# Attention phase: reordered tensor-engine slots, three score banks with one shared with the denominator, and reciprocals in four column parts

A Trainium2 kernel in raw Bass, reviewed for correctness before it was run.

## The reference

~~~python
import numpy as np
import jax
import jax.numpy as jnp
def _softmax(x, axis=-1):
    return jax.nn.softmax(x, axis=axis)
def _gelu(x):
    return jax.nn.gelu(x, approximate=True)
def _silu(x):
    return jax.nn.silu(x)
def _sigmoid(x):
    return jax.nn.sigmoid(x)
def _layernorm(x, axis=-1, eps=1e-05):
    m = jnp.mean(x, axis=axis, keepdims=True)
    v = jnp.var(x, axis=axis, keepdims=True)
    return (x - m) / jnp.sqrt(v + eps)
def _scatter_add(tgt, idx, src, axis=0):
    return tgt.at[idx].add(src)
def _segment_sum(src, seg, n):
    return jax.ops.segment_sum(src, seg, n)
kernel_name = 'mk_xattn_seq_d1_seqx_r4_8f010a'
def setup_inputs(seed: int=0):
    np.random.seed(seed)
    _w = jnp.asarray
    def _rec_inputs():
        import jax
        import jax.numpy as jnp
        _rk = jax.random.key(seed)
        x = -0.0003929 + 0.9999 * jax.random.normal(jax.random.fold_in(_rk, 1), (4, 512, 1024), jnp.float32)
        _lenS = 512 - jax.random.randint(jax.random.fold_in(_rk, 7), (4,), 0, max(1, 512 // 4) + 1, jnp.int32)
        _lenS2 = 1601 - jax.random.randint(jax.random.fold_in(_rk, 8), (4,), 0, max(1, 1601 // 4) + 1, jnp.int32)
        _ctx_4096P = jax.random.normal(jax.random.fold_in(_rk, 11), (4, 16, 1024), jnp.float32)
        _ctx_4096c = jax.random.dirichlet(jax.random.fold_in(_rk, 511), 0.3 * jnp.ones((16,), jnp.float32), (4, 1601))
        _ctx_4096t = jnp.einsum('bsk,bkd->bsd', _ctx_4096c, _ctx_4096P)
        _ctx_4096t = _ctx_4096t * jax.lax.rsqrt(jnp.mean(jnp.square(_ctx_4096t)) + 1e-12) * 0.953939
        ctx_4096 = 2.81802e-05 + 1.00001 * (_ctx_4096t + 0.3 * jax.random.normal(jax.random.fold_in(_rk, 611), (4, 1601, 1024), jnp.float32))
        return (x, ctx_4096)
    x, ctx_4096 = _rec_inputs()
    def _L0_xattn_setup():
        import jax, jax.numpy as jnp
        import numpy as np
        H = 1024
        NH = 32
        NKV = 8
        HD = H // NH
        R = 16
        SCALING = 32.0 / 16.0
        def _lora_linear(x, W, A, B):
            return x @ W + SCALING * (x @ A @ B)
        key = jax.random.key(seed)
        ks = jax.random.split(key, 16)
        d = {'hidden_states': jax.random.normal(ks[0], (4, 256, H), jnp.float32), 'traces': jax.random.normal(ks[1], (4, 256, H), jnp.float32), 'Wq': jax.random.normal(ks[2], (H, H), jnp.float32) * 0.02, 'Aq': jax.random.normal(ks[3], (H, R), jnp.float32) * 0.02, 'Bq': jax.random.normal(ks[4], (R, H), jnp.float32) * 0.02, 'Wk': jax.random.normal(ks[5], (H, NKV * HD), jnp.float32) * 0.02, 'Ak': jax.random.normal(ks[6], (H, R), jnp.float32) * 0.02, 'Bk': jax.random.normal(ks[7], (R, NKV * HD), jnp.float32) * 0.02, 'Wv': jax.random.normal(ks[8], (H, NKV * HD), jnp.float32) * 0.02, 'Av': jax.random.normal(ks[9], (H, R), jnp.float32) * 0.02, 'Bv': jax.random.normal(ks[10], (R, NKV * HD), jnp.float32) * 0.02, 'Wo': jax.random.normal(ks[11], (H, H), jnp.float32) * 0.02, 'Ao': jax.random.normal(ks[12], (H, R), jnp.float32) * 0.02, 'Bo': jax.random.normal(ks[13], (R, H), jnp.float32) * 0.02}
        return d
    _L0_xattn_all = _L0_xattn_setup()
    _L0_xattn_in = {k: v for k, v in _L0_xattn_all.items() if k in ('Wq', 'Aq', 'Bq', 'Wk', 'Ak', 'Bk', 'Wv', 'Av', 'Bv', 'Wo', 'Ao', 'Bo')}
    del _L0_xattn_all
    return {'x': x, 'ctx_4096': ctx_4096, 'L0_xattn_Wq': _L0_xattn_in['Wq'], 'L0_xattn_Aq': _L0_xattn_in['Aq'], 'L0_xattn_Bq': _L0_xattn_in['Bq'], 'L0_xattn_Wk': _L0_xattn_in['Wk'], 'L0_xattn_Ak': _L0_xattn_in['Ak'], 'L0_xattn_Bk': _L0_xattn_in['Bk'], 'L0_xattn_Wv': _L0_xattn_in['Wv'], 'L0_xattn_Av': _L0_xattn_in['Av'], 'L0_xattn_Bv': _L0_xattn_in['Bv'], 'L0_xattn_Wo': _L0_xattn_in['Wo'], 'L0_xattn_Ao': _L0_xattn_in['Ao'], 'L0_xattn_Bo': _L0_xattn_in['Bo']}
def reference(x, ctx_4096, L0_xattn_Wq, L0_xattn_Aq, L0_xattn_Bq, L0_xattn_Wk, L0_xattn_Ak, L0_xattn_Bk, L0_xattn_Wv, L0_xattn_Av, L0_xattn_Bv, L0_xattn_Wo, L0_xattn_Ao, L0_xattn_Bo):
    import jax
    import jax.numpy as jnp
    def _L0_xattn_ref(hidden_states, traces, Wq, Aq, Bq, Wk, Ak, Bk, Wv, Av, Bv, Wo, Ao, Bo):
        import jax, jax.numpy as jnp
        import numpy as np
        H = 1024
        NH = 32
        NKV = 8
        HD = H // NH
        R = 16
        SCALING = 32.0 / 16.0
        def _lora_linear(x, W, A, B):
            return x @ W + SCALING * (x @ A @ B)
        bsz, q_len, _ = hidden_states.shape
        t_len = traces.shape[1]
        groups = NH // NKV
        q = _lora_linear(hidden_states, Wq, Aq, Bq).reshape(bsz, q_len, NH, HD)
        q = jnp.transpose(q, (0, 2, 1, 3))
        k = _lora_linear(traces, Wk, Ak, Bk).reshape(bsz, t_len, NKV, HD)
        v = _lora_linear(traces, Wv, Av, Bv).reshape(bsz, t_len, NKV, HD)
        k = jnp.transpose(k, (0, 2, 1, 3))
        v = jnp.transpose(v, (0, 2, 1, 3))
        k = jnp.repeat(k, groups, axis=1)
        v = jnp.repeat(v, groups, axis=1)
        scores = jnp.einsum('bhqd,bhtd->bhqt', q, k) / jnp.sqrt(jnp.asarray(HD, q.dtype))
        attn = jax.nn.softmax(scores, axis=-1)
        context = jnp.einsum('bhqt,bhtd->bhqd', attn, v)
        context = jnp.transpose(context, (0, 2, 1, 3)).reshape(bsz, q_len, H)
        out = _lora_linear(context, Wo, Ao, Bo)
        return hidden_states + out
    x = _L0_xattn_ref(x, ctx_4096, L0_xattn_Wq, L0_xattn_Aq, L0_xattn_Bq, L0_xattn_Wk, L0_xattn_Ak, L0_xattn_Bk, L0_xattn_Wv, L0_xattn_Av, L0_xattn_Bv, L0_xattn_Wo, L0_xattn_Ao, L0_xattn_Bo)
    return x
_drawn_inputs = setup_inputs
def setup_inputs(seed=0):
    import zlib
    import numpy as np
    out = dict(_drawn_inputs(seed))
    spreads = {}
    factors = {'L0_xattn_Aq': 8.0, 'L0_xattn_Bq': 8.0, 'L0_xattn_Ak': 8.0, 'L0_xattn_Bk': 8.0}
    for name, (base, spread) in spreads.items():
        noise = np.random.default_rng([zlib.crc32(name.encode()), seed]).standard_normal(out[name].shape)
        drawn = base * np.exp(spread * noise) if base else spread * noise
        out[name] = jnp.asarray(drawn.astype(out[name].dtype))
    for name, factor in factors.items():
        out[name] = (out[name] * factor).astype(out[name].dtype)
    return out
~~~

## The kernel before

This version passed the check below.

~~~python
from contextlib import ExitStack
import numpy as np
import concourse.bass as bass
from concourse import mybir
F32 = mybir.dt.float32
F32R = mybir.dt.float32r
ALU = mybir.AluOpType
ACT = mybir.ActivationFunctionType
AX = mybir.AxisListType
B, Q, T, H = 4, 512, 1601, 1024
NH, NKV, R = 32, 8, 16
HD = H // NH
KV = NKV * HD
GH = NH // NKV
NG = B * NKV
LORA_SCALE = 2.0
P = 128
KT = H // P
NT = -(-T // P)
TP = NT * P
TL = T - (NT - 1) * P
BANK = 512
SCALE = float(HD) ** -0.5
TERMS = ((0, 0), (0, 1), (1, 0))
def fold_weights(nc, ctx, name, cols, pairs, done_sem):
    at = ctx.enter_context(nc.sbuf_tensor(f"{name}_at", [R, len(pairs), H], F32))
    lb = ctx.enter_context(nc.sbuf_tensor(f"{name}_lb", [R, cols], F32))
    raw = ctx.enter_context(nc.sbuf_tensor(f"{name}_raw", [P, KT, cols], F32))
    parts = ctx.enter_context(nc.sbuf_tensor(f"{name}_parts", [P, KT, 2, cols], F32R))
    lora_loaded = ctx.enter_context(nc.semaphore(f"{name}_lora_loaded"))
    tile_loaded = [ctx.enter_context(nc.semaphore(f"{name}_tile_loaded{k}")) for k in range(KT)]
    ab_ready = ctx.enter_context(nc.semaphore(f"{name}_ab_ready"))
    summed = ctx.enter_context(nc.semaphore(f"{name}_summed"))
    hi_done = ctx.enter_context(nc.semaphore(f"{name}_hi_done"))
    units = [(k, c) for k in range(KT) for c in range(0, cols, BANK)]
    def load(sp):
        for j, (a, b, w, c0) in enumerate(pairs):
            sp.dma_start(at[:, j, :], a).then_inc(lora_loaded, 16)
            sp.dma_start(lb[:, c0:c0 + b.shape[1]], b).then_inc(lora_loaded, 16)
        for k in range(KT):
            for a, b, w, c0 in pairs:
                sp.dma_start(raw[:, k, c0:c0 + b.shape[1]], w[k * P:(k + 1) * P, :]).then_inc(tile_loaded[k], 16)
    def products(pe, banks):
        pe.wait_ge(lora_loaded, 32 * len(pairs))
        for u, (k, c) in enumerate(units):
            if u >= len(banks):
                pe.wait_ge(summed, u - len(banks) + 1)
            for j, (_, b, _, c0) in enumerate(pairs):
                lo, hi = max(c, c0), min(c + BANK, c0 + b.shape[1])
                if lo < hi:
                    last = nc.tensor.matmul(banks[u % len(banks)][:, lo - c:hi - c], at[:, j, k * P:(k + 1) * P],
                                            lb[:, lo:hi], start=True, stop=True)
            last.then_inc(ab_ready, 1)
    def high_parts(act):
        for u, (k, c) in enumerate(units):
            act.wait_ge(summed, u + 1)
            nc.scalar.activation(parts[:, k, 0, c:c + BANK], raw[:, k, c:c + BANK], ACT.Copy).then_inc(hi_done, 1)
    def sums_and_low_parts(dve, banks):
        def low(u):
            k, c = units[u]
            dve.wait_ge(hi_done, u + 1)
            nc.vector.tensor_tensor(parts[:, k, 1, c:c + BANK], raw[:, k, c:c + BANK],
                                    parts[:, k, 0, c:c + BANK].bitcast(F32), ALU.subtract).then_inc(done_sem, 1)
        for u, (k, c) in enumerate(units):
            dve.wait_ge(tile_loaded[k], 16 * len(pairs))
            dve.wait_ge(ab_ready, u + 1)
            nc.vector.scalar_tensor_tensor(out=raw[:, k, c:c + BANK], in0=banks[u % len(banks)][:, :],
                                           scalar=LORA_SCALE, in1=raw[:, k, c:c + BANK],
                                           op0=ALU.mult, op1=ALU.add).then_inc(summed, 1)
            if u >= 1:
                low(u - 1)
        low(len(units) - 1)
    return parts, len(units), load, products, high_parts, sums_and_low_parts
def keys_and_values(nc, ctxT, wk, ak, bk, wv, av, bv, k_scr, v_scr):
    NC = -(-TP // BANK)
    assert NC % 2 == 0
    ends = [-(-NT * (c + 1) // NC) for c in range(NC)]
    starts = [0] + ends[:-1]
    widths = [(e - a) * P for a, e in zip(starts, ends)]
    MK = KV // P
    with ExitStack() as ctx:
        sb = lambda n, s, d: ctx.enter_context(nc.sbuf_tensor(n, s, d))
        sem = lambda n: ctx.enter_context(nc.semaphore(n))
        w_done = sem("wkv_done")
        w, w_units, w_load, w_products, w_high, w_low = fold_weights(
            nc, ctx, "wkv", 2 * KV, [(ak, bk, wk, 0), (av, bv, wv, KV)], w_done)
        raw = [sb(f"ctx_raw{i}", [P, KT, BANK], F32) for i in range(2)]
        parts = [sb(f"ctx_parts{i}", [P, 2, KT, BANK], F32R) for i in range(2)]
        k_out = [sb(f"k_out{i}", [P, 2, BANK], F32R) for i in range(MK)]
        v_out = sb("v_out", [P, NKV, NT, HD], F32)
        banks = [ctx.enter_context(nc.psum_tensor(f"kv_bank{i}", [P, BANK], F32)) for i in range(8)]
        k_bank, v_bank = banks[0:4], banks[4:8]
        ctx_loaded = [sem(f"ctx_loaded{i}") for i in range(2)]
        ctx_hi, ctx_lo = sem("ctx_hi"), sem("ctx_lo")
        k_ready, k_hi, k_lo = sem("k_ready"), sem("k_hi"), sem("k_lo")
        v_ready, v_hi, v_copied = sem("v_ready"), sem("v_hi"), sem("v_copied")
        k_stored, v_stored = [sem(f"k_stored{i}") for i in range(MK)], sem("v_stored")
        block = ctx.enter_context(nc.Block())
        def by_head(columns):
            return columns.rearrange("p (g d) -> p g d", g=NKV)
        def v_tiles_before(b, c):
            return b * NT + (ends[c - 2] + NT if c >= 2 else ends[c - 2])
        @block.sync
        def _(sp):
            def load(b, c):
                sp.wait_ge(ctx_lo, b * NC + c - 1 + NC)
                sp.dma_start(raw[c % 2][:, :, 0:widths[c]],
                             ctxT[bass.ds(b, 1), :, starts[c] * P:ends[c] * P].rearrange(
                                 "o (k p) t -> (o p) k t", p=P)).then_inc(ctx_loaded[c % 2], 16)
            def batch(b, last):
                for c in range(NC):
                    if c + 1 < NC:
                        load(b, c + 1)
                    elif not last:
                        load(b + 1, 0)
                    for m in range(MK):
                        sp.wait_ge(k_lo, b * (NC * MK) + c * MK + m + 1 + 4)
                        sp.dma_start(k_scr[bass.ds(b * KV + m * P, P), :, starts[c] * P:ends[c] * P],
                                     k_out[m][:, :, 0:widths[c]].bitcast(F32)).then_inc(k_stored[m], 16)
                sp.wait_ge(v_copied, (b + 2) * NT)
                sp.dma_start(v_scr[bass.ds(b * NKV, NKV), :, :].rearrange("g p f -> p g f"),
                             v_out[:, :, :, :].rearrange("p g t d -> p g (t d)")).then_inc(v_stored, 16)
            w_load(sp)
            load(0, 0)
            with sp.Fori(0, B - 1) as b:
                batch(b, False)
            batch(B - 1, True)
            for m in range(MK):
                sp.wait_ge(k_stored[m], (B * NC + 1) * 16)
            sp.wait_ge(v_stored, (B + 1) * 16)
        @block.scalar
        def _(act):
            def split(b, c):
                n = widths[c]
                act.wait_ge(ctx_loaded[c % 2], (b * (NC // 2) + c // 2 + 1) * 16)
                act.wait_ge(v_ready, v_tiles_before(b, c))
                nc.scalar.activation(parts[c % 2][:, 0, :, 0:n], raw[c % 2][:, :, 0:n], ACT.Copy).then_inc(ctx_hi, 1)
            def batch(b, last):
                for c in range(NC):
                    n = widths[c]
                    for m in range(MK):
                        u = b * (NC * MK) + c * MK + m
                        act.wait_ge(k_ready, u + 1)
                        act.wait_ge(k_stored[m], (b * NC + c + 1) * 16)
                        nc.scalar.activation(k_out[m][:, 0, 0:n], k_bank[(c * MK + m) % 4][:, 0:n],
                                             ACT.Copy).then_inc(k_hi, 1)
                    if c + 1 < NC:
                        split(b, c + 1)
                    elif not last:
                        split(b + 1, 0)
                    for t in range(starts[c], ends[c]):
                        act.wait_ge(v_ready, b * NT + t + 1 + NT)
                        if t == 0:
                            act.wait_ge(v_stored, (b + 1) * 16)
                        nc.scalar.activation(v_out[:, :, t, :], by_head(v_bank[t % 4][:, 0:KV]),
                                             ACT.Copy).then_inc(v_hi, 1)
            act.sem_inc(v_stored, 16)
            for m in range(MK):
                act.sem_inc(k_stored[m], 16)
            w_high(act)
            split(0, 0)
            with act.Fori(0, B - 1) as b:
                batch(b, False)
            batch(B - 1, True)
        @block.vector
        def _(dve):
            def split(b, c):
                n = widths[c]
                dve.wait_ge(ctx_hi, b * NC + c + 1)
                nc.vector.tensor_tensor(parts[c % 2][:, 1, :, 0:n], raw[c % 2][:, :, 0:n],
                                        parts[c % 2][:, 0, :, 0:n].bitcast(F32), ALU.subtract).then_inc(ctx_lo, 1)
            def batch(b, last):
                for c in range(NC):
                    n = widths[c]
                    for m in range(MK):
                        u = b * (NC * MK) + c * MK + m
                        dve.wait_ge(k_hi, u + 1)
                        nc.vector.tensor_tensor(k_out[m][:, 1, 0:n], k_bank[(c * MK + m) % 4][:, 0:n],
                                                k_out[m][:, 0, 0:n].bitcast(F32), ALU.subtract).then_inc(k_lo, 1)
                    if c + 1 < NC:
                        split(b, c + 1)
                    elif not last:
                        split(b + 1, 0)
                    for t in range(starts[c], ends[c]):
                        dve.wait_ge(v_hi, b * NT + t + 1)
                        nc.vector.tensor_tensor(v_out[:, :, t, :], by_head(v_bank[t % 4][:, KV:2 * KV]),
                                                v_out[:, :, t, :], ALU.add).then_inc(v_copied, 1)
            dve.sem_inc(v_copied, NT)
            dve.sem_inc(ctx_lo, NC)
            dve.sem_inc(k_lo, 4)
            w_low(dve, banks)
            split(0, 0)
            with dve.Fori(0, B - 1) as b:
                batch(b, False)
            batch(B - 1, True)
        @block.tensor
        def _(pe):
            pe.sem_inc(v_ready, NT)
            w_products(pe, banks)
            pe.wait_ge(w_done, w_units)
            with pe.Fori(0, B) as b:
                for c in range(NC):
                    n = widths[c]
                    x = parts[c % 2]
                    pe.wait_ge(ctx_lo, b * NC + c + 1 + NC)
                    for m in range(MK):
                        u = b * (NC * MK) + c * MK + m
                        pe.wait_ge(k_lo, u + 1)
                        for i, (k, (wp, xp)) in enumerate((k, t) for k in range(KT) for t in TERMS):
                            last = nc.tensor.matmul(k_bank[(c * MK + m) % 4][:, 0:n], w[:, k, wp, m * P:(m + 1) * P],
                                                    x[:, xp, k, 0:n], start=i == 0, stop=i == KT * len(TERMS) - 1)
                        last.then_inc(k_ready, 1)
                    for t in range(starts[c], ends[c]):
                        t0 = (t - starts[c]) * P
                        used = t - 4 + NT if t >= 4 else (NT - 1 - (NT - 1 - t) % 4)
                        pe.wait_ge(v_copied, b * NT + used + 1)
                        for k in range(KT):
                            nc.tensor.matmul(v_bank[t % 4][:, :], x[:, 0, k, t0:t0 + P], w[:, k, :, KV:2 * KV],
                                             start=k == 0, stop=k == KT - 1)
                            last = nc.tensor.matmul(v_bank[t % 4][:, 0:KV], x[:, 1, k, t0:t0 + P],
                                                    w[:, k, 0, KV:2 * KV], start=False, stop=k == KT - 1,
                                                    skip_group_check=True)
                        last.then_inc(v_ready, 1)
def queries(nc, xT, wq, aq, bq, q_scr):
    MQ = H // P
    with ExitStack() as ctx:
        sb = lambda n, s, d: ctx.enter_context(nc.sbuf_tensor(n, s, d))
        sem = lambda n: ctx.enter_context(nc.semaphore(n))
        w_done = sem("wq_done")
        w, w_units, w_load, w_products, w_high, w_low = fold_weights(nc, ctx, "wq", H, [(aq, bq, wq, 0)], w_done)
        raw = sb("x_raw", [P, KT, Q], F32)
        parts = [sb(f"x_parts{i}", [P, 2, KT, Q], F32R) for i in range(2)]
        q_out = [sb(f"q_out{i}", [P, 2, Q], F32R) for i in range(2)]
        banks = [ctx.enter_context(nc.psum_tensor(f"q_bank{i}", [P, Q], F32)) for i in range(MQ)]
        x_loaded, x_hi, x_lo = sem("x_loaded"), sem("x_hi"), sem("x_lo")
        q_ready, q_hi, q_lo = sem("q_ready"), sem("q_hi"), sem("q_lo")
        q_stored = [sem(f"q_stored{i}") for i in range(2)]
        block = ctx.enter_context(nc.Block())
        def evacuations(bb, half):
            return [((bb * 2 + half) * MQ + m, m, m % 2, (bb * 2 + half) * (MQ // 2) + m // 2) for m in range(MQ)]
        @block.sync
        def _(sp):
            def load(b):
                if not (isinstance(b, int) and b == 0):
                    sp.wait_ge(x_lo, b)
                sp.dma_start(raw[:, :, :], xT[bass.ds(b, 1), :, :].rearrange(
                    "o (k p) t -> (o p) k t", p=P)).then_inc(x_loaded, 16)
            def batch(b, more):
                if more:
                    load(b + 2)
                for m in range(MQ):
                    sp.wait_ge(q_lo, b * MQ + m + 1 + MQ)
                    sp.dma_start(q_scr[bass.ds(b * H + m * P, P), :, :],
                                 q_out[m % 2][:, :, :].bitcast(F32)).then_inc(q_stored[m % 2], 16)
            w_load(sp)
            load(0)
            load(1)
            with sp.Fori(0, B - 2) as b:
                batch(b, True)
            batch(B - 2, False)
            batch(B - 1, False)
            for s in range(2):
                sp.wait_ge(q_stored[s], (B * (MQ // 2) + 1) * 16)
        @block.scalar
        def _(act):
            for s in range(2):
                act.sem_inc(q_stored[s], 16)
            w_high(act)
            def split(bb, half):
                act.wait_ge(x_loaded, (bb * 2 + half + 1) * 16)
                act.wait_ge(q_ready, (bb * 2 + half + 1) * MQ)
                nc.scalar.activation(parts[half][:, 0], raw[:, :, :], ACT.Copy).then_inc(x_hi, 1)
            def batch(bb, half):
                for u, m, s, stores in evacuations(bb, half):
                    act.wait_ge(q_ready, u + 1 + 2 * MQ)
                    act.wait_ge(q_stored[s], (stores + 1) * 16)
                    nc.scalar.activation(q_out[s][:, 0, :], banks[m][:, :], ACT.Copy).then_inc(q_hi, 1)
            split(0, 0)
            with act.Fori(0, B // 2 - 1) as bb:
                split(bb, 1)
                batch(bb, 0)
                split(bb + 1, 0)
                batch(bb, 1)
            split(B // 2 - 1, 1)
            batch(B // 2 - 1, 0)
            batch(B // 2 - 1, 1)
        @block.vector
        def _(dve):
            dve.sem_inc(q_lo, MQ)
            w_low(dve, banks)
            def split(bb, half):
                dve.wait_ge(x_hi, bb * 2 + half + 1)
                nc.vector.tensor_tensor(parts[half][:, 1], raw[:, :, :], parts[half][:, 0].bitcast(F32),
                                        ALU.subtract).then_inc(x_lo, 1)
            def batch(bb, half):
                for u, m, s, _ in evacuations(bb, half):
                    dve.wait_ge(q_hi, u + 1)
                    nc.vector.tensor_tensor(q_out[s][:, 1, :], banks[m][:, :], q_out[s][:, 0, :].bitcast(F32),
                                            ALU.subtract).then_inc(q_lo, 1)
            split(0, 0)
            with dve.Fori(0, B // 2 - 1) as bb:
                split(bb, 1)
                batch(bb, 0)
                split(bb + 1, 0)
                batch(bb, 1)
            split(B // 2 - 1, 1)
            batch(B // 2 - 1, 0)
            batch(B // 2 - 1, 1)
        @block.tensor
        def _(pe):
            pe.sem_inc(q_ready, 2 * MQ)
            w_products(pe, banks)
            pe.wait_ge(w_done, w_units)
            with pe.Fori(0, B // 2) as bb:
                for half in range(2):
                    pe.wait_ge(x_lo, bb * 2 + half + 1)
                    for u, m, _, _ in evacuations(bb, half):
                        pe.wait_ge(q_lo, u + 1)
                        for i, (k, (wp, xp)) in enumerate((k, t) for k in range(KT) for t in TERMS):
                            last = nc.tensor.matmul(banks[m][:, :], w[:, k, wp, m * P:(m + 1) * P],
                                                    parts[half][:, xp, k, :], start=i == 0,
                                                    stop=i == KT * len(TERMS) - 1)
                        last.then_inc(q_ready, 1)
def attention(nc, k_scr, v_scr, q_scr, a_scr):
    S3 = 3 * HD
    QT = Q // P
    UNITS = GH * QT
    CH = 402
    NCH = 4
    assert CH % 2 == 0 and T <= NCH * CH <= TP
    PAIRS = UNITS * NCH // 2
    NS = 3
    HEAD = 3
    BUSY, CALM, FULL = (1, 1, 1, 1), (1, 1, 0, 0), (1, 1, 1, 0)
    PLAN = [BUSY, BUSY, BUSY, CALM, FULL, CALM, CALM, FULL, BUSY, CALM, CALM] + [(0, 0, 0, 0)] * 2
    BEFORE = [sum(map(sum, PLAN[:t])) for t in range(NT + 1)]
    assert len(PLAN) == NT and BEFORE[NT] == PAIRS
    RUNS = ((0, 1, 2, 3), (4, 5, 6, 7), (8, 9, 10))
    ADDS = sum(len(r) - 1 for r in RUNS)
    ADDED_AT = {t: sum(len(x) - 1 for x in RUNS[:j]) + max(i, 1) for j, r in enumerate(RUNS) for i, t in enumerate(r)}
    BLOCKS = (("run", 0, 8), ("run", 1, 12), ("tile", 11, NT), ("tile", 12, NT + 1), ("run", 2, NT + 2))
    BLOCK_OF = {(kind, x): i + 1 for i, (kind, x, _) in enumerate(BLOCKS)}
    TILES = GH * NT
    SB = len(BLOCKS)
    BODY = 3
    assert SB == 5 and all(t in ADDED_AT or ("tile", t) in BLOCK_OF for t in range(NT))
    PE_LOOPS = (NG - 2) // BODY
    SP_LOOPS = (NG - NS) // BODY
    with ExitStack() as ctx:
        sb = lambda n, s, d: ctx.enter_context(nc.sbuf_tensor(n, s, d))
        ps = lambda n, s: ctx.enter_context(nc.psum_tensor(n, s, F32))
        sem = lambda n: ctx.enter_context(nc.semaphore(n))
        k_stack = [sb(f"k_stack{i}", [S3 + 1, TP], F32R) for i in range(NS)]
        q_stack = [sb(f"q_stack{i}", [S3 + 1, GH * Q], F32R) for i in range(NS)]
        values = [sb(f"values{i}", [P, NT * HD], F32) for i in range(NS)]
        ones = sb("ones", [P, HD], F32)
        probs = [sb(f"probs{t}", [P, GH * Q], F32) for t in range(NT)]
        run_sum = [sb(f"run_sum{i}", [P, GH * Q], F32) for i in range(len(RUNS))]
        part_max = sb("part_max", [P, UNITS, 2], F32)
        neg_max = sb("neg_max", [P, HD], F32R)
        neg_max_t = sb("neg_max_t", [P, HD], F32)
        context, denom = sb("context", [P, Q], F32), sb("denom", [P, Q], F32)
        recip, attn = sb("recip", [P, Q], F32), sb("attn", [P, Q], F32)
        attn_parts = sb("attn_parts", [P, 2, Q], F32R)
        first = ps("first", [P, NCH, BANK])
        second = [ps(f"second{i}", [P, BANK]) for i in range(2)]
        context_ps, denom_ps = ps("context_ps", [P, Q]), ps("denom_ps", [P, Q])
        consts_ready = sem("consts_ready")
        stacked = [sem(f"stacked{i}") for i in range(NS)]
        first_ready, first_read = sem("first_ready"), sem("first_read")
        neg_ready, neg_turned, neg_stacked = sem("neg_ready"), sem("neg_turned"), sem("neg_stacked")
        second_ready, exp_done = sem("second_ready"), sem("exp_done")
        context_done, denom_done = sem("context_done"), sem("denom_done")
        added = sem("added")
        context_copied, denom_copied = sem("context_copied"), sem("denom_copied")
        recip_done, attn_done, hi_done, lo_done = sem("recip_done"), sem("attn_done"), sem("a_hi_done"), sem("a_lo_done")
        attn_stored = sem("attn_stored")
        block = ctx.enter_context(nc.Block())
        LOADS = 7
        def exps(n, t):
            return n * TILES + (t + 1) * GH + 2
        def pairs_of(slots):
            return [q for t in slots for q in range(BEFORE[t], BEFORE[t + 1])]
        @block.sync
        def _(sp):
            def load(n, s):
                kr = k_scr[bass.ds(n * HD, HD), :, :]
                qr = q_scr[bass.ds(n * P, P), :, :].rearrange("(h d) c q -> d c h q", d=HD)
                for r, part in enumerate((0, 0, 1)):
                    sp.dma_start(k_stack[s][r * HD:(r + 1) * HD, :].bitcast(F32), kr[:, part, :]).then_inc(stacked[s], 16)
                for r, part in enumerate((0, 1, 0)):
                    sp.dma_start(q_stack[s][r * HD:(r + 1) * HD, :].bitcast(F32).rearrange("d (h q) -> d h q", h=GH),
                                 qr[:, part]).then_inc(stacked[s], 16)
            def load_values(n, s):
                sp.dma_start(values[s][:, :], v_scr[bass.ds(n, 1), :, :].rearrange("o p f -> (o p) f")).then_inc(stacked[s], 16)
            def stack_max(n, s):
                sp.wait_ge(neg_turned, n + 1)
                row = q_stack[s][S3:S3 + 1, :].bitcast(F32).rearrange("o (u i c) -> o i u c", i=P // HD, c=HD)
                for i in range(P // HD):
                    sp.dma_start(row[:, i], neg_max_t[i * HD:i * HD + UNITS, :]).then_inc(neg_stacked, 16)
            def store(n):
                sp.wait_ge(lo_done, n + 2)
                sp.dma_start(a_scr[bass.ds(n, 1), :, :, :].rearrange("o p c q -> (o p) c q"),
                             attn_parts[:, :, :].bitcast(F32)).then_inc(attn_stored, 16)
            def group(n, s):
                known = isinstance(n, int)
                if not (known and n + 1 >= NG):
                    stack_max(n + 1, (s + 1) % NS)
                if not (known and n + NS >= NG):
                    sp.wait_ge(second_ready, (n + 1) * TILES)
                    load(n + NS, s)
                    sp.wait_ge(context_done, (n + 2) * NT)
                    load_values(n + NS, s)
                if not (known and n == 0):
                    store(n - 1)
            for n in range(NS):
                load(n, n)
                load_values(n, n)
            stack_max(0, 0)
            for n in range(BODY):
                group(n, n)
            with sp.Fori(1, SP_LOOPS) as i:
                for s in range(BODY):
                    group(i * BODY + s, s)
            for n in range(SP_LOOPS * BODY, NG):
                group(n, n % NS)
            store(NG - 1)
            sp.wait_ge(attn_stored, (NG + 1) * 16)
        @block.gpsimd
        def _(pool):
            def add_runs(n):
                count = 0
                for j, run in enumerate(RUNS):
                    pool.wait_ge(denom_done, n * SB + BLOCK_OF["run", j])
                    for i in range(1, len(run)):
                        pool.wait_ge(exp_done, exps(n, run[i]))
                        if i > 1:
                            pool.wait_ge(added, (n + 1) * ADDS + count)
                        nc.gpsimd.tensor_tensor(run_sum[j][:, :], (probs[run[0]] if i == 1 else run_sum[j])[:, :],
                                                probs[run[i]][:, :], ALU.add).then_inc(added, 1)
                        count += 1
            def low_part(n):
                pool.wait_ge(hi_done, n + 1)
                nc.gpsimd.tensor_tensor(attn_parts[:, 1, :], attn[:, :], attn_parts[:, 0, :].bitcast(F32),
                                        ALU.subtract).then_inc(lo_done, 1)
            pool.sem_inc(added, ADDS)
            add_runs(0)
            with pool.Fori(1, NG) as n:
                add_runs(n)
                low_part(n - 1)
            low_part(NG - 1)
        @block.scalar
        def _(act):
            act.sem_inc(exp_done, 2)
            def tile(n, t):
                rows = P if t < NT - 1 else TL
                act.wait_ge(context_done, n * NT + t + 1)
                if t in ADDED_AT:
                    act.wait_ge(added, n * ADDS + ADDED_AT[t])
                else:
                    act.wait_ge(denom_done, n * SB + BLOCK_OF["tile", t])
                for h in range(GH):
                    act.wait_ge(second_ready, n * TILES + t * GH + h + 1)
                    nc.scalar.activation(probs[t][0:rows, h * Q:(h + 1) * Q], second[h % 2][0:rows, :], ACT.Exp,
                                         scale=SCALE).then_inc(exp_done, 1)
            def copy_context(n):
                act.wait_ge(context_done, (n + 2) * NT)
                act.wait_ge(attn_done, n + 1)
                nc.scalar.activation(context[:, :], context_ps[:, :], ACT.Copy).then_inc(context_copied, 1)
            def copy_denom(n):
                act.wait_ge(denom_done, (n + 2) * SB)
                nc.scalar.activation(denom[:, :], denom_ps[:, :], ACT.Copy).then_inc(denom_copied, 1)
            for t in range(HEAD):
                tile(0, t)
            with act.Fori(0, NG - 1) as n:
                for t in range(HEAD, NT):
                    tile(n, t)
                tile(n + 1, 0)
                copy_context(n)
                for t in range(1, HEAD):
                    tile(n + 1, t)
                copy_denom(n)
            for t in range(HEAD, NT):
                tile(NG - 1, t)
            copy_context(NG - 1)
            copy_denom(NG - 1)
        @block.vector
        def _(dve):
            dve.sem_inc(attn_done, 1)
            dve.sem_inc(lo_done, 1)
            dve.sem_inc(attn_stored, 16)
            nc.vector.memset(ones[:, :], 1.0).then_inc(consts_ready, 1)
            nc.vector.memset(neg_max[:, :].bitcast(F32), 0.0).then_inc(consts_ready, 1)
            for s in range(NS):
                nc.vector.memset(k_stack[s][S3:S3 + 1, :].bitcast(F32), 1.0).then_inc(consts_ready, 1)
            def read_pairs(n, slots):
                for q in pairs_of(slots):
                    dve.wait_ge(first_ready, n * PAIRS + q + 1)
                    half = q % 2
                    nc.vector.tensor_reduce(part_max[:, q // 2, half:half + 1], first[:, 2 * half:2 * half + 2, 0:CH],
                                            AX.XY, ALU.max).then_inc(first_read, 1)
            def finish_max(n):
                dve.wait_ge(first_read, (n + 1) * PAIRS)
                nc.vector.tensor_reduce(neg_max[:, 0:UNITS], part_max[:, :, :], AX.X, ALU.max,
                                        negate=True).then_inc(neg_ready, 1)
                dve.wait_ge(neg_ready, n + 1)
                if not (isinstance(n, int) and n == 0):
                    dve.wait_ge(neg_stacked, n * (P // HD) * 16)
                nc.vector.transpose(neg_max_t[:, :], neg_max[:, :].bitcast(F32)).then_inc(neg_turned, 1)
            def divide(n):
                dve.wait_ge(denom_copied, n + 1)
                nc.vector.reciprocal(recip[:, :], denom[:, :]).then_inc(recip_done, 1)
                dve.wait_ge(recip_done, n + 1)
                dve.wait_ge(context_copied, n + 1)
                dve.wait_ge(lo_done, n + 1)
                nc.vector.tensor_tensor(attn[:, :], context[:, :], recip[:, :], ALU.mult).then_inc(attn_done, 1)
                dve.wait_ge(attn_done, n + 2)
                dve.wait_ge(attn_stored, (n + 1) * 16)
                nc.vector.tensor_copy(attn_parts[:, 0, :], attn[:, :]).then_inc(hi_done, 1)
            dve.wait_ge(consts_ready, 2 + NS)
            read_pairs(0, range(NT))
            finish_max(0)
            read_pairs(1, range(NT))
            finish_max(1)
            read_pairs(2, range(HEAD))
            with dve.Fori(1, NG - 2) as n:
                read_pairs(n + 1, range(HEAD, NT))
                finish_max(n + 1)
                divide(n - 1)
                read_pairs(n + 2, range(HEAD))
            read_pairs(NG - 1, range(HEAD, NT))
            finish_max(NG - 1)
            for n in range(NG - 3, NG):
                divide(n)
        @block.tensor
        def _(pe):
            pe.sem_inc(context_done, NT)
            pe.sem_inc(denom_done, SB)
            def first_scores(n, s, slot, step, load=None):
                q0 = BEFORE[slot] + sum(PLAN[slot][:step])
                for q in range(q0, q0 + PLAN[slot][step]):
                    u, half = divmod(q, 2)
                    if q == 0:
                        pe.wait_ge(stacked[s], load * (LOADS * 16))
                    if not (isinstance(n, int) and n * PAIRS + q < 2):
                        pe.wait_ge(first_read, n * PAIRS + q - 1)
                    for c in (2 * half, 2 * half + 1):
                        last = nc.tensor.matmul(first[:, c, 0:CH], q_stack[s][0:S3, u * P:(u + 1) * P],
                                                k_stack[s][0:S3, c * CH:(c + 1) * CH], start=True, stop=True)
                    last.then_inc(first_ready, 1)
            def second_scores(n, s, t, heads):
                rows = P if t < NT - 1 else TL
                for h in heads:
                    pe.wait_ge(exp_done, n * TILES + t * GH + h + 1)
                    nc.tensor.matmul(second[h % 2][0:rows, :], k_stack[s][:, t * P:t * P + rows],
                                     q_stack[s][:, h * Q:(h + 1) * Q], start=True, stop=True).then_inc(second_ready, 1)
            def context_tile(n, s, t):
                rows = P if t < NT - 1 else TL
                pe.wait_ge(exp_done, exps(n, t))
                if t == 0 and not (isinstance(n, int) and n == 0):
                    pe.wait_ge(context_copied, n)
                for h in range(GH):
                    last = nc.tensor.matmul(context_ps[h * HD:(h + 1) * HD, :], values[s][0:rows, t * HD:(t + 1) * HD],
                                            probs[t][0:rows, h * Q:(h + 1) * Q], start=t == 0, stop=t == NT - 1)
                last.then_inc(context_done, 1)
            def denom_product(source, rows, start, stop):
                for h in range(GH):
                    last = nc.tensor.matmul(denom_ps[h * HD:(h + 1) * HD, :], ones[0:rows, :],
                                            source[0:rows, h * Q:(h + 1) * Q], start=start, stop=stop)
                last.then_inc(denom_done, 1)
            def denominators(n, i):
                kind, x, _ = BLOCKS[i]
                if kind == "run":
                    source, rows = run_sum[x], P
                    pe.wait_ge(added, (n + 1) * ADDS + ADDED_AT[RUNS[x][-1]])
                else:
                    source, rows = probs[x], P if x < NT - 1 else TL
                    pe.wait_ge(exp_done, exps(n, x))
                if i == 0 and not (isinstance(n, int) and n == 0):
                    pe.wait_ge(denom_copied, n)
                for h in range(GH):
                    last = nc.tensor.matmul(denom_ps[h * HD:(h + 1) * HD, :], ones[0:rows, :],
                                            source[0:rows, h * Q:(h + 1) * Q], start=i == 0, stop=i == SB - 1)
                last.then_inc(denom_done, 1)
            def stacked_max(n):
                pe.wait_ge(neg_stacked, (n + 1) * (P // HD) * 16)
            def slot(n, s, t, before=None, ahead=True, load=None):
                nxt = (s + 1) % NS
                if t == 0:
                    stacked_max(n)
                second_scores(n, s, t, (0, 1))
                if ahead:
                    first_scores(n + 1, nxt, t, 0, load)
                if t >= 1:
                    context_tile(n, s, t - 1)
                elif before is not None:
                    context_tile(before, (s - 1) % NS, NT - 1)
                if ahead:
                    first_scores(n + 1, nxt, t, 1, load)
                second_scores(n, s, t, (2, 3))
                if ahead:
                    first_scores(n + 1, nxt, t, 2, load)
                for i, (_, _, at) in enumerate(BLOCKS):
                    if at == t:
                        denominators(n, i)
                    elif at == t + NT and before is not None:
                        denominators(before, i)
                if ahead:
                    first_scores(n + 1, nxt, t, 3, load)
            def group(i, s, ahead):
                n = i * BODY + s
                for t in range(HEAD, NT):
                    slot(n, s, t, ahead=ahead >= 1)
                if ahead >= 1:
                    for t in range(HEAD):
                        slot(n + 1, (s + 1) % NS, t, before=n, ahead=ahead >= 2, load=i + (s + 2) // NS + 1)
                else:
                    context_tile(n, s, NT - 1)
                    for j, (_, _, at) in enumerate(BLOCKS):
                        if at >= NT:
                            denominators(n, j)
            pe.wait_ge(consts_ready, 2 + NS)
            for t in range(NT):
                for step in range(4):
                    first_scores(0, 0, t, step, 1)
            for t in range(HEAD):
                slot(0, 0, t, load=1)
            with pe.Fori(0, PE_LOOPS) as i:
                for s in range(BODY):
                    group(i, s, 2)
            for n in range(PE_LOOPS * BODY, NG):
                group(n // BODY, n % BODY, NG - 1 - n)
def output(nc, a_scr, wo, ao, bo, x, out):
    QT, NN = Q // P, H // BANK
    UN = QT * NN
    with ExitStack() as ctx:
        sb = lambda n, s, d: ctx.enter_context(nc.sbuf_tensor(n, s, d))
        sem = lambda n: ctx.enter_context(nc.semaphore(n))
        w_done = sem("wo_done")
        w, w_units, w_load, w_products, w_high, w_low = fold_weights(nc, ctx, "wo", H, [(ao, bo, wo, 0)], w_done)
        parts = [sb(f"a_parts{i}", [P, NKV, 2 * Q], F32R) for i in range(2)]
        res = sb("res", [P, QT, H], F32)
        banks = [ctx.enter_context(nc.psum_tensor(f"o_bank{i}", [P, BANK], F32)) for i in range(UN)]
        a_loaded = [sem(f"a_loaded{i}") for i in range(2)]
        x_loaded, o_ready, o_added, o_stored = sem("res_loaded"), sem("o_ready"), sem("o_added"), sem("o_stored")
        block = ctx.enter_context(nc.Block())
        @block.sync
        def _(sp):
            w_load(sp)
            with sp.Fori(0, B // 2) as bb:
                for half in range(2):
                    b = bb * 2 + half
                    sp.wait_ge(o_ready, (b + 1) * UN)
                    sp.dma_start(parts[half][:, :, :].bitcast(F32), a_scr[bass.ds(b * NKV, NKV), :, :, :].rearrange(
                        "g p c q -> p g (c q)")).then_inc(a_loaded[half], 16)
        @block.scalar
        def _(act):
            act.sem_inc(o_stored, 16)
            w_high(act)
            with act.Fori(0, B) as b:
                act.wait_ge(o_stored, (b + 1) * 16)
                act.dma_start(res[:, :, :], x[bass.ds(b, 1), :, :].rearrange(
                    "o (t p) n -> (o p) t n", p=P)).then_inc(x_loaded, 16)
                act.wait_ge(o_added, (b + 2) * UN)
                act.dma_start(out[bass.ds(b, 1), :, :].rearrange("o (t p) n -> (o p) t n", p=P),
                              res[:, :, :]).then_inc(o_stored, 16)
            act.wait_ge(o_stored, (B + 1) * 16)
        @block.vector
        def _(dve):
            dve.sem_inc(o_added, UN)
            w_low(dve, banks)
            with dve.Fori(0, B) as b:
                dve.wait_ge(x_loaded, (b + 1) * 16)
                for u in range(UN):
                    qt, nn = divmod(u, NN)
                    dve.wait_ge(o_ready, (b + 2) * UN + u + 1)
                    r = res[:, qt, nn * BANK:(nn + 1) * BANK]
                    nc.vector.tensor_tensor(r, banks[u][:, :], r, ALU.add).then_inc(o_added, 1)
        @block.tensor
        def _(pe):
            pe.sem_inc(o_ready, 2 * UN)
            w_products(pe, banks)
            pe.wait_ge(w_done, w_units)
            with pe.Fori(0, B // 2) as bb:
                for half in range(2):
                    b = bb * 2 + half
                    pe.wait_ge(a_loaded[half], (bb + 1) * 16)
                    for u in range(UN):
                        qt, nn = divmod(u, NN)
                        pe.wait_ge(o_added, b * UN + u + 1)
                        for i, (k, (xp, wp)) in enumerate((k, t) for k in range(KT) for t in TERMS):
                            q0 = xp * Q + qt * P
                            last = nc.tensor.matmul(banks[u][:, :], parts[half][:, k, q0:q0 + P],
                                                    w[:, k, wp, nn * BANK:(nn + 1) * BANK], start=i == 0,
                                                    stop=i == KT * len(TERMS) - 1)
                        last.then_inc(o_ready, 1)
def build(nc, xT, x, ctxT, wq, aq, bq, wk, ak, bk, wv, av, bv, wo, ao, bo, out):
    k_scr = nc.dram_tensor("k_scr", (B * KV, 2, TP), F32).ap()
    v_scr = nc.dram_tensor("v_scr", (NG, P, NT * HD), F32).ap()
    q_scr = nc.dram_tensor("q_scr", (B * H, 2, Q), F32).ap()
    a_scr = nc.dram_tensor("a_scr", (NG, P, 2, Q), F32).ap()
    keys_and_values(nc, ctxT, wk, ak, bk, wv, av, bv, k_scr, v_scr)
    queries(nc, xT, wq, aq, bq, q_scr)
    attention(nc, k_scr, v_scr, q_scr, a_scr)
    output(nc, a_scr, wo, ao, bo, x, out)
def kernel(**inputs):
    import concourse.bacc as bacc
    from concourse.bass_utils import run_bass_kernel_spmd
    g = {k.replace("L0_xattn_", ""): np.asarray(v) for k, v in inputs.items()}
    ctx = g["ctx_4096"]
    arrays = {
        "xT": g["x"].transpose(0, 2, 1),
        "x": g["x"],
        "ctxT": np.pad(ctx, ((0, 0), (0, TP - T), (0, 0)), mode="edge").transpose(0, 2, 1),
    }
    for s in "qkvo":
        arrays[f"W{s}"], arrays[f"A{s}T"], arrays[f"B{s}"] = g[f"W{s}"], g[f"A{s}"].T, g[f"B{s}"]
    arrays = {f"in_{k}": np.ascontiguousarray(v) for k, v in arrays.items()}
    nc = bacc.Bacc("TRN2", target_bir_lowering=False, num_devices=1)
    args = [nc.dram_tensor(k, v.shape, mybir.dt.from_np(v.dtype), kind="ExternalInput").ap() for k, v in arrays.items()]
    out = nc.dram_tensor("out", (B, Q, H), F32, kind="ExternalOutput").ap()
    build(nc, *args, out)
    return run_bass_kernel_spmd(nc, [arrays], core_ids=[0]).results[0]["out"]
~~~

## The change

The change gives the exponentials a third PSUM score bank by letting `second[2]` double as `denom_ps`. All denominator products of a group move into the first five slots of the next group, and the bank returns to score tiles once the scalar engine has copied the sums out. Each slot's tensor-engine work is now spelled as a string of steps in `ORDER`. The vector engine computes the reciprocal in four column parts between its max reductions, so that no long operation holds up the first scores.

~~~diff
--- before.py
+++ after.py
@@ -329,22 +329,26 @@
     NCH = 4
     assert CH % 2 == 0 and T <= NCH * CH <= TP
     PAIRS = UNITS * NCH // 2
     NS = 3
-    HEAD = 3
-    BUSY, CALM, FULL = (1, 1, 1, 1), (1, 1, 0, 0), (1, 1, 1, 0)
-    PLAN = [BUSY, BUSY, BUSY, CALM, FULL, CALM, CALM, FULL, BUSY, CALM, CALM] + [(0, 0, 0, 0)] * 2
-    BEFORE = [sum(map(sum, PLAN[:t])) for t in range(NT + 1)]
-    assert len(PLAN) == NT and BEFORE[NT] == PAIRS
+    HEAD = 5
+    BUSY, CALM, LATE = "01CP23PDPP", "01C23PP", "01C23"
+    ORDER = ["CPDP0P1P23"] + [BUSY] * (HEAD - 1) + [CALM] * 6 + [LATE] * 2
+    BEFORE = [sum(o.count("P") for o in ORDER[:t]) for t in range(NT + 1)]
+    assert len(ORDER) == NT and BEFORE[NT] == PAIRS
+    RECIP_SLOTS = (6, 8, 10)
+    RECIPS = len(RECIP_SLOTS) + 1
+    BANK_OF = [j % 2 if j < HEAD * GH else (j - HEAD * GH) % 3 for j in range(GH * NT)]
     RUNS = ((0, 1, 2, 3), (4, 5, 6, 7), (8, 9, 10))
     ADDS = sum(len(r) - 1 for r in RUNS)
     ADDED_AT = {t: sum(len(x) - 1 for x in RUNS[:j]) + max(i, 1) for j, r in enumerate(RUNS) for i, t in enumerate(r)}
-    BLOCKS = (("run", 0, 8), ("run", 1, 12), ("tile", 11, NT), ("tile", 12, NT + 1), ("run", 2, NT + 2))
+    BLOCKS = (("run", 0, NT), ("run", 1, NT + 1), ("tile", 11, NT + 2), ("tile", 12, NT + 3), ("run", 2, NT + 4))
     BLOCK_OF = {(kind, x): i + 1 for i, (kind, x, _) in enumerate(BLOCKS)}
     TILES = GH * NT
     SB = len(BLOCKS)
     BODY = 3
-    assert SB == 5 and all(t in ADDED_AT or ("tile", t) in BLOCK_OF for t in range(NT))
+    assert all("D" in ORDER[at % NT] for _, _, at in BLOCKS)
+    assert all(t in ADDED_AT or ("tile", t) in BLOCK_OF for t in range(NT))
     PE_LOOPS = (NG - 2) // BODY
     SP_LOOPS = (NG - NS) // BODY
     with ExitStack() as ctx:
         sb = lambda n, s, d: ctx.enter_context(nc.sbuf_tensor(n, s, d))
@@ -362,10 +366,10 @@
         context, denom = sb("context", [P, Q], F32), sb("denom", [P, Q], F32)
         recip, attn = sb("recip", [P, Q], F32), sb("attn", [P, Q], F32)
         attn_parts = sb("attn_parts", [P, 2, Q], F32R)
         first = ps("first", [P, NCH, BANK])
-        second = [ps(f"second{i}", [P, BANK]) for i in range(2)]
-        context_ps, denom_ps = ps("context_ps", [P, Q]), ps("denom_ps", [P, Q])
+        second = [ps(f"second{i}", [P, BANK]) for i in range(3)]
+        context_ps, denom_ps = ps("context_ps", [P, Q]), second[2]
         consts_ready = sem("consts_ready")
         stacked = [sem(f"stacked{i}") for i in range(NS)]
         first_ready, first_read = sem("first_ready"), sem("first_read")
         neg_ready, neg_turned, neg_stacked = sem("neg_ready"), sem("neg_turned"), sem("neg_stacked")
@@ -460,10 +464,10 @@
                 else:
                     act.wait_ge(denom_done, n * SB + BLOCK_OF["tile", t])
                 for h in range(GH):
                     act.wait_ge(second_ready, n * TILES + t * GH + h + 1)
-                    nc.scalar.activation(probs[t][0:rows, h * Q:(h + 1) * Q], second[h % 2][0:rows, :], ACT.Exp,
-                                         scale=SCALE).then_inc(exp_done, 1)
+                    nc.scalar.activation(probs[t][0:rows, h * Q:(h + 1) * Q], second[BANK_OF[t * GH + h]][0:rows, :],
+                                         ACT.Exp, scale=SCALE).then_inc(exp_done, 1)
             def copy_context(n):
                 act.wait_ge(context_done, (n + 2) * NT)
                 act.wait_ge(attn_done, n + 1)
                 nc.scalar.activation(context[:, :], context_ps[:, :], ACT.Copy).then_inc(context_copied, 1)
@@ -506,55 +510,70 @@
                 dve.wait_ge(neg_ready, n + 1)
                 if not (isinstance(n, int) and n == 0):
                     dve.wait_ge(neg_stacked, n * (P // HD) * 16)
                 nc.vector.transpose(neg_max_t[:, :], neg_max[:, :].bitcast(F32)).then_inc(neg_turned, 1)
+            def reciprocals(n, part):
+                cols = slice(part * Q // RECIPS, (part + 1) * Q // RECIPS)
+                dve.wait_ge(denom_copied, n + 1)
+                nc.vector.reciprocal(recip[:, cols], denom[:, cols]).then_inc(recip_done, 1)
             def divide(n):
-                dve.wait_ge(denom_copied, n + 1)
-                nc.vector.reciprocal(recip[:, :], denom[:, :]).then_inc(recip_done, 1)
-                dve.wait_ge(recip_done, n + 1)
+                dve.wait_ge(recip_done, (n + 1) * RECIPS)
                 dve.wait_ge(context_copied, n + 1)
                 dve.wait_ge(lo_done, n + 1)
                 nc.vector.tensor_tensor(attn[:, :], context[:, :], recip[:, :], ALU.mult).then_inc(attn_done, 1)
                 dve.wait_ge(attn_done, n + 2)
                 dve.wait_ge(attn_stored, (n + 1) * 16)
                 nc.vector.tensor_copy(attn_parts[:, 0, :], attn[:, :]).then_inc(hi_done, 1)
+            def middle(n, divided=True):
+                for t in range(HEAD, NT):
+                    read_pairs(n + 1, (t,))
+                    if divided and t in RECIP_SLOTS:
+                        reciprocals(n - 1, RECIP_SLOTS.index(t))
+                finish_max(n + 1)
+                if divided:
+                    reciprocals(n - 1, RECIPS - 1)
+                    divide(n - 1)
             dve.wait_ge(consts_ready, 2 + NS)
             read_pairs(0, range(NT))
             finish_max(0)
-            read_pairs(1, range(NT))
-            finish_max(1)
+            read_pairs(1, range(HEAD))
+            middle(0, divided=False)
             read_pairs(2, range(HEAD))
             with dve.Fori(1, NG - 2) as n:
-                read_pairs(n + 1, range(HEAD, NT))
-                finish_max(n + 1)
-                divide(n - 1)
+                middle(n)
                 read_pairs(n + 2, range(HEAD))
-            read_pairs(NG - 1, range(HEAD, NT))
-            finish_max(NG - 1)
-            for n in range(NG - 3, NG):
+            middle(NG - 2)
+            for n in (NG - 2, NG - 1):
+                for part in range(RECIPS):
+                    reciprocals(n, part)
                 divide(n)
         @block.tensor
         def _(pe):
             pe.sem_inc(context_done, NT)
             pe.sem_inc(denom_done, SB)
-            def first_scores(n, s, slot, step, load=None):
-                q0 = BEFORE[slot] + sum(PLAN[slot][:step])
-                for q in range(q0, q0 + PLAN[slot][step]):
-                    u, half = divmod(q, 2)
-                    if q == 0:
-                        pe.wait_ge(stacked[s], load * (LOADS * 16))
-                    if not (isinstance(n, int) and n * PAIRS + q < 2):
-                        pe.wait_ge(first_read, n * PAIRS + q - 1)
-                    for c in (2 * half, 2 * half + 1):
-                        last = nc.tensor.matmul(first[:, c, 0:CH], q_stack[s][0:S3, u * P:(u + 1) * P],
-                                                k_stack[s][0:S3, c * CH:(c + 1) * CH], start=True, stop=True)
-                    last.then_inc(first_ready, 1)
-            def second_scores(n, s, t, heads):
+            def first_scores(n, s, q, load=None):
+                u, half = divmod(q, 2)
+                if q == 0:
+                    pe.wait_ge(stacked[s], load * (LOADS * 16))
+                if not (isinstance(n, int) and n * PAIRS + q < 2):
+                    pe.wait_ge(first_read, n * PAIRS + q - 1)
+                for c in (2 * half, 2 * half + 1):
+                    last = nc.tensor.matmul(first[:, c, 0:CH], q_stack[s][0:S3, u * P:(u + 1) * P],
+                                            k_stack[s][0:S3, c * CH:(c + 1) * CH], start=True, stop=True)
+                last.then_inc(first_ready, 1)
+            def second_scores(n, s, t, h):
                 rows = P if t < NT - 1 else TL
-                for h in heads:
-                    pe.wait_ge(exp_done, n * TILES + t * GH + h + 1)
-                    nc.tensor.matmul(second[h % 2][0:rows, :], k_stack[s][:, t * P:t * P + rows],
-                                     q_stack[s][:, h * Q:(h + 1) * Q], start=True, stop=True).then_inc(second_ready, 1)
+                if t == 0 and h == 0:
+                    pe.wait_ge(neg_stacked, (n + 1) * (P // HD) * 16)
+                j = t * GH + h
+                if j > HEAD * GH and BANK_OF[j] == 2 and 2 not in BANK_OF[HEAD * GH:j]:
+                    if not (isinstance(n, int) and n == 0):
+                        pe.wait_ge(denom_copied, n)
+                else:
+                    user = max(i for i in range(-2, j) if BANK_OF[i] == BANK_OF[j])
+                    pe.wait_ge(exp_done, n * TILES + user + 1 + 2)
+                nc.tensor.matmul(second[BANK_OF[j]][0:rows, :], k_stack[s][:, t * P:t * P + rows],
+                                 q_stack[s][:, h * Q:(h + 1) * Q], start=True, stop=True).then_inc(second_ready, 1)
             def context_tile(n, s, t):
                 rows = P if t < NT - 1 else TL
                 pe.wait_ge(exp_done, exps(n, t))
                 if t == 0 and not (isinstance(n, int) and n == 0):
@@ -575,39 +594,35 @@
                     pe.wait_ge(added, (n + 1) * ADDS + ADDED_AT[RUNS[x][-1]])
                 else:
                     source, rows = probs[x], P if x < NT - 1 else TL
                     pe.wait_ge(exp_done, exps(n, x))
-                if i == 0 and not (isinstance(n, int) and n == 0):
-                    pe.wait_ge(denom_copied, n)
+                if i == 0:
+                    user = max(j for j in range(TILES) if BANK_OF[j] == 2)
+                    pe.wait_ge(exp_done, n * TILES + user + 1 + 2)
                 for h in range(GH):
                     last = nc.tensor.matmul(denom_ps[h * HD:(h + 1) * HD, :], ones[0:rows, :],
                                             source[0:rows, h * Q:(h + 1) * Q], start=i == 0, stop=i == SB - 1)
                 last.then_inc(denom_done, 1)
-            def stacked_max(n):
-                pe.wait_ge(neg_stacked, (n + 1) * (P // HD) * 16)
             def slot(n, s, t, before=None, ahead=True, load=None):
-                nxt = (s + 1) % NS
-                if t == 0:
-                    stacked_max(n)
-                second_scores(n, s, t, (0, 1))
-                if ahead:
-                    first_scores(n + 1, nxt, t, 0, load)
-                if t >= 1:
-                    context_tile(n, s, t - 1)
-                elif before is not None:
-                    context_tile(before, (s - 1) % NS, NT - 1)
-                if ahead:
-                    first_scores(n + 1, nxt, t, 1, load)
-                second_scores(n, s, t, (2, 3))
-                if ahead:
-                    first_scores(n + 1, nxt, t, 2, load)
-                for i, (_, _, at) in enumerate(BLOCKS):
-                    if at == t:
-                        denominators(n, i)
-                    elif at == t + NT and before is not None:
-                        denominators(before, i)
-                if ahead:
-                    first_scores(n + 1, nxt, t, 3, load)
+                q = BEFORE[t]
+                for step in ORDER[t]:
+                    if step == "P":
+                        if ahead:
+                            first_scores(n + 1, (s + 1) % NS, q, load)
+                        q += 1
+                    elif step == "C":
+                        if t >= 1:
+                            context_tile(n, s, t - 1)
+                        elif before is not None:
+                            context_tile(before, (s - 1) % NS, NT - 1)
+                    elif step == "D":
+                        for i, (_, _, at) in enumerate(BLOCKS):
+                            if at == t:
+                                denominators(n, i)
+                            elif at == t + NT and before is not None:
+                                denominators(before, i)
+                    else:
+                        second_scores(n, s, t, int(step))
             def group(i, s, ahead):
                 n = i * BODY + s
                 for t in range(HEAD, NT):
                     slot(n, s, t, ahead=ahead >= 1)
@@ -619,11 +634,10 @@
                     for j, (_, _, at) in enumerate(BLOCKS):
                         if at >= NT:
                             denominators(n, j)
             pe.wait_ge(consts_ready, 2 + NS)
-            for t in range(NT):
-                for step in range(4):
-                    first_scores(0, 0, t, step, 1)
+            for q in range(PAIRS):
+                first_scores(0, 0, q, 1)
             for t in range(HEAD):
                 slot(0, 0, t, load=1)
             with pe.Fori(0, PE_LOOPS) as i:
                 for s in range(BODY):
~~~

## The check

The check is the build for the chip, then a run in the instruction-level simulator with its race detector on. The run must end, and the outputs must be finite and agree with the reference within bounds. The ways it can end:

A. it passes
B. a data race: two accesses to the same memory (SBUF, PSUM or DRAM) that nothing orders, a PSUM bank conflict among them
C. a semaphore race: a wait that different increments can meet, or an increment or clear that is not ordered with a wait and can change what the wait sees
D. deadlock or hang: instructions wait on each other for ever, whether the build finds the cycle, the simulator stops, or the run times out
E. NaN or inf turns up in an output or on the way
F. wrong values: finite, but they differ from the reference by more than the check allows
G. a read of memory that was never written or still holds another tile's data, or an access out of bounds
H. the build refuses the kernel: no space, an operand or instruction that the hardware rules do not allow, or a check of the builder such as low-precision accumulation
I. the chip stops the program with an error

## The review, before the run

**Plan counts.** Slot 0 has four `P`, the four `BUSY` slots sixteen, the six `CALM` slots twelve and `LATE` none: 32 = `PAIRS`. The vector engine reads pairs through the same `BEFORE`, so its order matches the tensor engine's. `first_scores` still waits for pair q-2, and `load` is passed wherever q is 0.

**Score banks.** Tiles j<20 alternate banks 0 and 1; j>=20 rotate over three.
- j=20 and 21 follow users 18 and 19.
- At a group's start, `range(-2, j)` reads `BANK_OF[50]=0` and `BANK_OF[51]=1`. Thus j=0 waits for `n*52+1`, which is the exp of j=50 one group earlier (`exp_done` starts at 2).
- j=23 falls back to user 20, and j=25 to user 22.
- Scores are issued in j order in every slot string, so the `second_ready` counts hold.

**Shared bank 2, the place that deserves the least trust.** Its last score user is j=49.
- Block 0 waits for `n * TILES + user + 1 + 2` = 52n+52, exactly the count after that exp.
- Blocks 0 to 4 run in slots 0 to 4 of the next group, where every score has j<20 and uses only banks 0 and 1. No `start` can clear the open denominator group; the Trainium skill's PSUM page makes that clear bank-wide in each written quadrant.
- The scalar engine runs `copy_denom(n)` after `tile(n+1, 4)`, on `denom_done >= (n+2)*5`.
- The first score in bank 2 of group n+1 is j=22. It takes the special branch and waits for `denom_copied >= n+1`. In group 0 that wait is for zero, and no denominator is yet pending.

**Deadlock.**
- Block 4 comes after all four scores of slot 4, so `tile(n+1, 4)` can finish, then the copy, then j=22. Block 4 needs only group n's adds.
- The vector engine waits for `denom_copied >= n` at t=6 of `middle(n)`. The copy depends on slot 4 of group n, whose pairs 0 to 19 were read before `middle(n)` began.
- `copy_context(n)` waits for `divide(n-1)` in `middle(n)`. That divide needs `context_copied` n, `lo_done` n and `store(n-2)`, all from earlier work.
- GpSimd finishes `add_runs(n)` before it waits in `low_part(n-1)`.
- In slot 0, `C` precedes the scores and needs only the previous group's exps.

**Buffers used again.**
- `denom`: `copy_denom(n)` follows `copy_context(n)`, which waits for `attn_done >= n+1`. That implies all four reciprocals of n-1 have been read.
- `recip`: the next part 0 is issued after `dve.wait_ge(attn_done, n + 2)`.
- `recip_done`: four increments per group, against `(n + 1) * RECIPS`. Each part covers 128 columns.
- `run_sum`, `probs[11]` and `probs[12]`: `BLOCK_OF` still numbers the blocks in issue order 1 to 5, so the waits on `denom_done` name the right products.
- `probs[0..10]`: `context_done` and `added` waits are unchanged.
- `context_ps`: tile 0 of n+1 waits for `context_copied`, and `context_tile(n, 12)` leads slot 0.
- `part_max` and `neg_max_t` keep their `neg_ready` and `neg_stacked` waits. The tensor engine waits for `neg_stacked` at t=0, h=0, before any read of row 96.

**Prologue and tail.** With `before` None, slots of group 0 skip `C` at t=0 and all `D`. Divides run for 0..28 in the loop, 29 in `middle(NG - 2)`, then 30 and 31. The last group's else branch takes every block, since all have `at >= NT`.

**Build, memory, numerics.** PSUM is 4+3+1 = 8 banks. `copy_denom` reads 128 partitions, all written by the four 32-row products. The 65-row tile is sliced on both sides. The denominator sums the same terms, so numerics are unchanged.

Chances: A 91%, B 2%, C 1%, D 3%, E 0.5%, F 1%, G 0.5%, H 0.8%, I 0.2%.

Forecast: A

## The result

The version passed the check.

## Why

No run with a part left out is shown, so what follows is code reading that the pass agrees with.

**Bank 2, from scores to sums.** The last score tile in `second[2]` is j=49, since (49-20)%3 is 2. Block 0 of `denominators` then opens the bank with `start=i == 0`. Its new wait asks for `n * TILES + user + 1 + 2`, which is 52n+52, the count after that tile's exponential.

That order is in fact held twice. `ORDER[0]` begins with `C`, and `context_tile(n, s, NT - 1)` waits for `exps(n, t)`, which is 52n+54 at t=12. In the tail, `context_tile(n, s, NT - 1)` also comes before the blocks.

**Bank 2 while the sums are open.** Blocks 0 to 4 run in slots 0 to 4 of the next group. Scores there have j below 20, and `j % 2` keeps them in banks 0 and 1. Had the rotation over three begun at j=12, with the waits made to match, the scores j=14 and j=17 with `start=True` would have fallen into the open bank, in slots 3 and 4. On the rule in the Trainium skill's PSUM page, each would clear the written-bits, overwrite the sums with scores and set the bits again, so a later block would add to the scores instead of to the sums. Not run.

**Bank 2, from sums back to scores.** The first later tile there is j=22, in slot 5. It takes the branch `pe.wait_ge(denom_copied, n)`. Without that wait the tensor engine could overwrite the sums before `copy_denom` reads them. Not run.

The same wait replaces the deleted one in block 0. In tensor-engine order, j=22 of group n stands before the blocks of group n, which run in the next group's first slots.

**No cycle at that wait.** In tensor-engine order, block 4 stands in slot 4 and j=22 in slot 5. The scalar engine runs `tile(n + 1, t)` up to t=4 and then `copy_denom(n)`, which waits for `(n + 2) * SB`. So the waiter at j=22 needs a copy whose last product has already been issued.

If block 4 stood in slot 5 after j=22, the tensor engine would wait for a copy that needs a product later in its own code. That would be a deadlock. Moving the block alone would trip the assert that looks for `"D"` in `ORDER`. Not run.

**Reciprocals.** Four increments per group meet `dve.wait_ge(recip_done, (n + 1) * RECIPS)`. With the old `n + 1` kept, `divide(1)` would ask for 2, which group 0 had already supplied, and the multiply would have no wait on group 1's last part. Not run.

`denom` is safe because `copy_context(n)` waits for `attn_done` at n+1. That means the multiply in `divide(n-1)` is done, and so are the four reciprocals before it.

**Moved wait.** `neg_stacked` is now waited for at t=0, h=0. The steps before it in slot 0 do not read row 96: `first_scores` uses rows `0:S3`, and the other products do not read the stacks.

**Plan counts.** `BEFORE` ends at 32, and both the vector and the tensor engine take their pairs from it.

The pass does not show which of two overlapping waits carried an order in time. It says nothing of whether the new slot order is faster.

## On a chip

No chip run is shown. The Trainium skill's PSUM page says that two engines in one bank and quadrant at once raise a collision error and can spoil data. The shared bank therefore rests on the `second_ready`, `exp_done`, `denom_done` and `denom_copied` waits holding under the chip's own timing, which a simulator pass supports but does not prove.

## The review in hindsight

The forecast was right. The deciding step was the trace of bank 2 through its whole cycle: j=49, blocks 0 to 4, the copy, then j=22. It was done with semaphore counts and paired with the remark that "every score has j<20" while the sums are open. Noting that block 4 comes before j=22 ruled out a deadlock at that wait.

Three points were thinner than they could be. The review presents the count 52n+52 at block 0 as the guard for j=49, although the `C` step before it in slot 0 already waits for 52n+54. It does not say outright that the deleted `denom_copied` wait in block 0 is covered by j=22 of the same group, earlier in tensor-engine order. The phrase "all four reciprocals of n-1 have been read" is loose: what matters is that those reciprocals have finished reading `denom`. None of these changes the result.

## What to carry to other kernels

When one PSUM bank is given a second role, follow it through a full cycle and name the wait at each handover, in both directions. Check also that no `start` matmul of the other role can fall inside the open accumulation, because on trn2 it clears the written-bits for the whole bank in the quadrants it writes. When an instruction is split into parts, recount every wait on its semaphore, and any starting value of that semaphore, for the number of parts. When a wait is deleted, find the earlier wait on the same engine that covers it.
